# A change to a kernel

A Trainium2 kernel in raw Bass. Each change is traced through the code before it is run; then its result is given, and at the end why.

## The inputs

From the reference program:

~~~python
kernel_name = 'mk_macaron_d1_jaxref_r8_b0f5b7'
~~~

The reference program's inputs, by name, type and shape:

~~~text
L0_attn_x: float32 [16, 256, 128]
L0_attn_W_attn: float32 [128, 384]
L0_attn_b_attn: float32 [384]
L0_attn_W_proj: float32 [128, 128]
L0_attn_b_proj: float32 [128]
L0_ffn_Wg: float32 [16, 128]
L0_ffn_bg: float32 [16]
L0_ffn_Wgu: float32 [16, 128, 256]
L0_ffn_bgu: float32 [16, 256]
L0_ffn_Wd: float32 [16, 128, 128]
L0_ffn_bd: float32 [16, 128]
~~~

## The kernel

This version passes the check below. Parts that the changes do not touch are left out, as marked.

~~~python
from contextlib import ExitStack
import numpy as np
import concourse.bass as bass
from concourse import mybir
F32 = mybir.dt.float32
F32R = mybir.dt.float32r
BF16 = mybir.dt.bfloat16
I32 = mybir.dt.int32
U32 = mybir.dt.uint32
ALU = mybir.AluOpType
ACT = mybir.ActivationFunctionType
AX = mybir.AxisListType
P = 128
B, T, C = 16, 256, 128
N = B * T
NT = N // P
QUAD = 4
NQ = NT // QUAD
GROUPS = ((0, 1), (1, 2), (2, 4), (4, 8))
GROUPS_2 = tuple((q, q + 1) for q in range(NQ))
MERGED = NQ - 2
E, TOPK, F = 16, 2, 128
# ... lines 23 to 30 stand in the diff
TABW = 2 * MOST
LAST = C - 1
UNROLL = 8
DUOS = UNROLL // 2
TURNS = TILES // UNROLL
PAIRS = TILES // 2
TURNS_OF = tuple(((hi - lo) * QUAD * TOPK + E) // UNROLL for lo, hi in SIDE_QUADS)
FIRST_TURN = tuple(sum(TURNS_OF[:p]) for p in range(2 * SIDES + 1))
FIRST_PAIR = tuple(turn * DUOS for turn in FIRST_TURN)
STORED_TURNS = (0, TURNS, 2 * TURNS, 2 * TURNS, 2 * TURNS + TURNS_OF[3])
SENT = TURNS_OF[SIDES] * UNROLL - 1
ALPHA, LIMIT, EPS = 1.702, 7.0, 1e-5
ROUND = 1.5 * 2.0 ** 23
EW = 2 * F + C
WB = EW + C
NEG = -1e30
NEG_BELOW = 1e8
H, D = 16, 8
SCALE = D ** -0.5
GRP = 4
QT = T // P
HALF = P // 2
PARTS = HALF // D
QUARTER = P // 4
MAXP = 2
SLOTS = 4
UNITS = SLOTS * GRP
TURNS_A = B // SLOTS
ROUTED = {
    "stats": (12, 20, 28, 36, 44, 52),
    "rows": (14, 22, 30, 38, 46, 54),
    "logits": (15, 23, 31, 39, 47, 55),
    "best": (21, 29, 37, 45, 53, 57),
    "choice": (22, 30, 38, 46, 54, 58),
    "mask": (22, 30, 38, 46, 54, 58),
# ... lines 66 to 72 stand in the diff
K_U = 306
K_DUMP, K_KEEP, K_ONE = 338, 339, 340
K_Z, K_MQ, K_MK = 342, 470, 598
K_SEL = K_MK + 2 * P
K_EW = K_SEL + 2 * P
K_TOKEN = K_EW + E
K_W = K_TOKEN + TOPK * SENT_TILES
def shape_constants():
    p = np.arange(P)
    k = np.zeros((P, K_W), np.float32)
    k[:, K_ID:K_ID + P] = np.eye(P)
    k[:, K_TRI:K_TRI + P] = p[:, None] < p[None, :]
    k[:, K_E:K_E + E] = np.arange(E)
    k[:, K_EW:K_EW + E] = np.arange(E) * WB
    for g in range(SIDES):
        k[:, K_BASE + g * E:K_BASE + (g + 1) * E] = P + (g * E + np.arange(E)) * REGION
    k[:, K_ROW] = p
    k[:, K_ROW128] = p * P
    e = np.arange(E)
    k[:E, K_U:K_U + E] = e[:, None] <= e[None, :]
    k[:E, K_U + E:K_U + 2 * E] = e[:, None] < e[None, :]
    k[:, K_MQ:K_MQ + P] = np.where(p[None, :] > p[:, None], NEG, 0)
    for half in range(2):
        k[:, K_MK + half * P:K_MK + (half + 1) * P] = np.where(p[None, :] > half * HALF + p[:, None] % HALF, NEG, 0)
    k[:, K_DUMP] = (TOPK * SENT_TILES * P + p).astype(np.int32).view(np.float32)
    k[:, K_KEEP], k[:, K_ONE] = p < LAST, p == LAST
    for n in range(TOPK * SENT_TILES):
        k[:, K_TOKEN + n] = (n * P + p).astype(np.int32).view(np.float32)
    for g in range(2):
        for part in range(MAXP):
            for half in range(2):
                k[half * HALF + part * 2 + g, K_SEL + g * P:K_SEL + (g + 1) * P] = 1
    return k
class Chain:
    def __init__(self, eng, sem):
        self.eng, self.sem, self.count, self.turns = eng, sem, 0, 0
    def mark(self, ins):
        ins.then_inc(self.sem, 1)
        self.count += 1
        return self.count + self.turns
    def wait(self, value=None):
        self.eng.wait_ge(self.sem, self.count + self.turns if value is None else value)
    def begin(self, turn, per_turn):
        self.start, self.per_turn = self.count, per_turn
        self.turns = turn * per_turn
    def end(self, turns):
        assert self.count - self.start == self.per_turn, (self.count - self.start, self.per_turn)
        self.count = self.start + turns * self.per_turn
        self.turns = 0
def build_block(nc, x, w_g, g_last, w_gu, up_last, w_d, b_d, attn_last, b_proj, w_attn, w_proj, konst, out):
    ctx = ExitStack()
    with ctx:
        def sb(name, shape, dt=F32):
            return ctx.enter_context(nc.sbuf_tensor(name, shape, dt))
        def sem(name):
            return ctx.enter_context(nc.semaphore(name))
        banks = ctx.enter_context(nc.psum_tensor("banks", [P, 8, 512], F32))
        bank = [banks[:, i, :] for i in range(8)]
        rows_dram = nc.dram_tensor("rows_by_expert", (P + SIDES * E * REGION, C), F32, kind="Internal").ap()
        stack_dram = [[nc.dram_tensor(f"{n}_by_part{i}", (P, PARTS, QUAD * P), BF16, kind="Internal").ap() for i in range(2)] for n in "qk"]
        results_dram = [nc.dram_tensor(f"results_by_tile{g}", ((TILES - 1) * P, C), F32, kind="Internal").ap() for g in range(SIDES)]
        by_token_dram = nc.dram_tensor("results_by_token", (TOPK * SENT_TILES * P, C), F32, kind="Internal").ap()
        xs = sb("x_resident", [P, QT + NT, C])
        xr = xs[:, QT:, :]
        kc = sb("konst_sb", [P, K_W])
        ident = kc[:, K_ID:K_ID + P]
        tri = sb("tri", [P, P], BF16)
        ones = sb("ones", [P, P], BF16)
        utri = sb("utri", [E, 2 * E], BF16)
        wg = sb("wg", [P, E])
        w_all = sb("w_experts", [P, E * WB])
        zeros = sb("zeros", [P, C])
        bias_in = sb("bias_in", [1, C])
        bias_hi = sb("bias_hi", [1, C], BF16)
        bias_mid = sb("bias_mid", [1, C], BF16)
        bias_lo = sb("bias_lo", [1, C], BF16)
        bias3 = sb("bias3", [3, C], BF16)
        by_token = sb("by_token", [P, NT * TOPK * C])
        VW = 6 * 2 * D
        vz = by_token[:, 0:SLOTS * QT * GRP * VW].rearrange("p (a w) -> p a w", w=VW)
# ... lines 153 to 165 left out
        macc = sb("macc", [P, 2 * (NQ + SIDES), E], BF16)
# ... lines 167 to 235 left out
        def side_of(f, q):
            return int(q >= SIDE_QUADS[2 * f][1])
# ... lines 238 to 270 left out
        def reads_until(n):
            return sum(at <= n for step in ("logits", "ranks") for at in ROUTED[step]) + 2 * (n >= TABLE_COUNTS) + (n >= TABLE_SUMS)
# ... lines 273 to 279 left out
        s_vec = sem("s_vec")
# ... lines 281 to 288 left out
        s_mask = sem("s_mask")
# ... lines 290 to 292 left out
        s_count = sem("s_count")
# ... lines 294 to 393 left out
        def _(sp):
# ... lines 395 to 444 left out
            for f in range(2):
# ... lines 446 to 451 left out
                sp.wait_ge(s_scat[0], 16 * TOPK * QUAD * (QSIDE + f * SIDE_QUADS[2][1]))
# ... lines 453 to 462 left out
                sp.wait_ge(s_scat[1], 16 * TOPK * QUAD * (QSIDE + f * (NQ - SIDE_QUADS[2][1])))
# ... lines 464 to 470 left out
            for q in range(SIDE_QUADS[2][1]):
# ... lines 472 to 479 left out
        def _(pool):
# ... lines 481 to 493 left out
            def gather(q, to, done, those, paces=None):
                for j in those:
# ... lines 496 to 498 left out
                    pool.indirect_dma_start(
                        out=to[:, j, :], out_offset=None,
                        in_=results_dram[q // QSIDE], in_offset=bass.IndirectOffsetOnAxis(ap=tilepos[:, c:c + 1], axis=0)).then_inc(done, 16)
            def gather_pair(x, those, paces):
                if x % QSIDE == 0 and those[0] == 0:
                    stored(x // QSIDE)
# ... lines 505 to 541 left out
            def scatter(f, those, paces=None):
                for j in those:
# ... lines 544 to 546 left out
                    if f == 1 and side_of(f, q) == 0:
                        i, choice = j % QUAD, j // QUAD % TOPK
                        c = (q * QUAD + i) * TOPK + choice
                        if i == 0:
# ... lines 551 to 554 left out
                            ids = K_TOKEN + choice * SENT_TILES + q * QUAD
# ... lines 556 to 562 left out
            def send(tile):
                t, u = tile // UNROLL, tile % UNROLL
                pool.wait_ge(s_ysb[u // 2], FIRST_TURN[SIDES] + t + 1)
                pool.indirect_dma_start(
                    out=by_token_dram, out_offset=bass.IndirectOffsetOnAxis(ap=token_of(t, u), axis=0),
                    in_=result_of(tile), in_offset=None,
                    bounds_check=TOPK * SENT_TILES * P - 1, oob_is_err=False).then_inc(s_sent if t else s_sent_first, 16)
            def of_quads(lo, hi):
                return range(lo * QUAD * TOPK, hi * QUAD * TOPK)
            for f in range(2):
# ... lines 573 to 644 left out
                else:
# ... lines 646 to 652 left out
                    for q in range(SIDE_QUADS[2][1], NQ):
# ... lines 654 to 740 left out
        def _(act):
# ... lines 742 to 763 left out
            for f in range(2):
# ... lines 765 to 768 left out
                def weigh_tokens():
                    act.wait_ge(s_mask, (f + 1) * NQ)
# ... lines 771 to 950 left out
        def _(dve):
# ... lines 952 to 959 left out
            for f in range(2):
# ... lines 961 to 1017 left out
                def spread_mask(q):
# ... lines 1019 to 1024 left out
                    nc.vector.tensor_tensor(macc[:, before(f, q) + 1, :], macc[:, before(f, q), :], msum[:, q, :], ALU.add).then_inc(s_mask, 1)
# ... lines 1026 to 1055 left out
                def router(t, s, reading):
                    n = t * UNITS + s
                    if reading:
# ... lines 1059 to 1064 left out
                        if n == TABLE_COUNTS:
                            table_counts(2)
                        if n == TABLE_SUMS:
# ... lines 1068 to 1126 left out
                def in_tiles(p):
                    g = p % SIDES
                    lo, hi = SIDE_QUADS[p]
# ... lines 1130 to 1151 left out
                if f == 0:
# ... lines 1153 to 1170 left out
                    for q in range(NQ):
# ... lines 1172 to 1177 left out
                        if q < 2:
                            stats(QSIDE + 2 * q)
                            stats(QSIDE + 2 * q + 1)
# ... lines 1181 to 1184 left out
                        if q == QSIDE - 1:
                            table(0)
                        if q >= QSIDE:
                            adjust(q - QSIDE)
# ... lines 1189 to 1474 left out
                    tokens_first(steps.divide)
                if steps.project is not None:
                    channels_first(steps.project)
                if small:
                    pe.wait_ge(a_mT, n + 2)
                    small_products(n)
                elif steps.max_next:
                    max_T(*after(t, s, 1))
                weights(t, s, after(t, s, 2) if steps.scores_next else None)
                if steps.x is not None:
                    rows_T(steps.x)
                if s0 > 0:
                    weigh_values(*after(t0, s0 - 1, 0))
                if steps.project is not None:
                    project_out(steps.project)
                if routed(n, "rows") is not None:
                    bank7_read(t, s)
                    turn_rows(routed(n, "rows"))
            def units():
                late_scores(0, 0)
                early_scores(0, 0)
                late_scores(0, 1)
                max_T(0, 0)
                early_scores(0, 1)
                for k in range(DUOS):
                    pe.wait_ge(s_ysb[k], 2 * TURNS)
                pe.wait_ge(a_xT, 2)
                attention_units(unit)
                weigh_values(TURNS_A - 1, UNITS - 1)
                bank7_free(TURNS_A - 1, UNITS - 1)
            def last_batch(at):
                if at == 0:
                    tokens_first(B - 1)
                if at == 1:
                    channels_first(B - 1)
                if at == 2:
                    project_out(B - 1)
                if at == 4:
                    pe.wait_ge(a_x2, B + 1)
            return first_pair, units, last_batch
        @block.tensor
        def _(pe):
            pe.wait_ge(s_const, 48)
            pe.wait_ge(s_setup, 2)
            for f in range(2):
                def transposes(q):
                    pe.wait_ge(s_xn, f * NQ + q + 1)
                    if q >= 2:
                        pe.wait_ge(s_xnT, f * NQ + q - 1)
                    to = turn_bank(f, q)
                    for i in range(QUAD):
                        last = nc.tensor.transpose(to[:, i * P:(i + 1) * P], rows_of(f, q)[:, i, :], ident)
                    last.then_inc(s_xnTp, 1)
                def logits(q):
                    pe.wait_ge(s_xnT, f * NQ + q + 1)
                    if q >= 2:
                        pe.wait_ge(s_mask, f * NQ + q - 1)
                    for i in range(QUAD):
                        last = nc.tensor.matmul(logits_bank(f, q)[:, i * E:(i + 1) * E], xnT_of(f, q)[:, i * P:(i + 1) * P], wg[:, :],
                                                start=True, stop=True)
                    last.then_inc(s_logit, 1)
                def ranks(q):
                    pe.wait_ge(s_mask, f * NQ + q + 1)
                    if q >= 2:
                        pe.wait_ge(s_pos, f * NQ + q - 1)
                    o = ranks_bank(f, q)
                    nc.tensor.matmul(o, tri[:, :], mask[:, QUAD * q:QUAD * q + QUAD, :].rearrange("p n e -> p (n e)"), start=True, stop=False)
                    for i in range(QUAD - 1):
                        n = QUAD - 1 - i
                        nc.tensor.matmul(o[:, (i + 1) * E:].rearrange("p (n e) -> p n e", n=n), ones[:, :],
                                         mask[:, QUAD * q + i, :].unsqueeze(1).to_broadcast([P, n, E]), start=False, stop=False)
                    nc.tensor.matmul(o.rearrange("p (n e) -> p n e", n=QUAD), ones[:, :],
                                     macc[:, before(f, q), :].unsqueeze(1).to_broadcast([P, QUAD, E]), start=False, stop=True).then_inc(s_rank, 1)
                def small_products(n):
                    if routed(n, "logits") is not None:
                        logits(routed(n, "logits"))
                    if routed(n, "ranks") is not None:
                        ranks(routed(n, "ranks"))
                    if n == TABLE_COUNTS:
                        counts(2)
                    if n == TABLE_SUMS:
                        sums(2)
                def counts(p):
                    of_side = macc[:, before(f, SIDE_QUADS[p][1] - 1) + 1, :]
                    nc.tensor.matmul(counts_bank(p)[0:E, 0:P], of_side, ones[:, :], start=True, stop=True)
                    nc.tensor.matmul(counts_bank(p)[:, P:P + E], ones[:, :], of_side, start=True, stop=True).then_inc(s_count, 1)
                def sums(p):
                    pe.wait_ge(s_ntile, p + 1)
                    nc.tensor.matmul(cum_bank(p), ntile[:, :], utri[:, :], start=True, stop=True).then_inc(s_cum, 1)
                if f == 0:
                    first_pair, units, last_batch = attention_tensor(pe, small_products, transposes)
                else:
                    units()
                def table(p):
                    counts(p)
                    sums(p)
                    pe.wait_ge(s_table, p + 1)
                if f == 0:
                    for q in range(NQ):
                        transposes(q)
                        logits(q)
                        if q == 0 or q > 1 and q != QSIDE:
                            ranks(max(q - 1, 0))
                        if q == QSIDE - 1:
                            ranks(q)
                            table(0)
                    ranks(NQ - 1)
                    table(1)
                def last_groups(p, t, k):
                    if p != SIDES:
                        return
                    at = t * DUOS + k
                    if at == 0:
                        transposes(MERGED)
                    if at == 1:
                        logits(MERGED)
                    last_batch(at)
                    if at == 3:
                        ranks(MERGED)
                    if at == 5:
                        transposes(MERGED + 1)
                    if at == 6:
                        logits(MERGED + 1)
                    if at == 8:
                        ranks(MERGED + 1)
                        counts(3)
                    if at == 11:
                        sums(3)
                def turn_x(p, t, k):
                    for i in range(tiles_in(p, t, k)):
                        loads = FIRST_TURN[p] - p * (2 * k + i == UNROLL - 1)
                        pe.wait_ge(s_xt[2 * k + i], loads * 16 + (t * 16 + 16))
                    for i in range(tiles_in(p, t, k)):
                        last = nc.tensor.transpose(bank[k % 2][:, i * P:(i + 1) * P], x_tile(p, t, 2 * k + i), ident)
                    last.then_inc(s_xTp, 1)
                def gate_up(p, t, k):
                    pe.wait_ge(s_w, FIRST_PAIR[p] + (t * DUOS + (k + 1)))
                    pe.wait_ge(s_xT, FIRST_PAIR[p] + (t * DUOS + (k + 1)))
                    beyond_first(pe, s_gated, FIRST_PAIR[p] + (t * DUOS + (k - 1)))
                    for i in range(tiles_in(p, t, k)):
                        for which in range(2):
                            for h in range(2):
                                at = which * 2 * P + i * P
                                last = nc.tensor.matmul(bank[2 + k % 2][h * HALF:(h + 1) * HALF, at:at + P],
                                                        w_tile[:, 2 * k + i, which * F + h * HALF:which * F + (h + 1) * HALF],
                                                        xT[:, k % 2, i * P:(i + 1) * P], start=True, stop=True)
                    last.then_inc(s_gu, 1)
                def down(p, t, k):
                    pe.wait_ge(s_gated, FIRST_PAIR[p] + (t * DUOS + (k + 1)))
                    beyond_first(pe, s_ysb[(k + 2) % DUOS], FIRST_TURN[p] + (t + k // 2))
                    n = tiles_in(p, t, k)
                    for i in range(n):
                        for h in range(2):
                            last = nc.tensor.matmul(bank[6 + k % 2][h * HALF:(h + 1) * HALF, i * C:(i + 1) * C],
                                                    gT[:, k, i * P + h * HALF:i * P + (h + 1) * HALF],
                                                    w_tile[:, 2 * k + i, 2 * F:EW], start=i == 0, stop=i == n - 1)
                    last.then_inc(s_y, 1)
                expert_passes(pe, f, (1, turn_x), (2, gate_up), (4, down), hook=first_pair if f == 0 else last_groups)
class Steps:
    def __init__(self, t, s):
        v, j = s // GRP, s % GRP
        b = t * SLOTS + v
        last = isinstance(t, int) and t == TURNS_A - 1
        half = v // 2
        self.half = 1 - half
        def pair(ahead):
# ... lines 1641 to 1750 left out
~~~

## The check

Each version is built for the chip and then run in the instruction-level simulator with its race detector on. The run must end, and the outputs must be finite and agree with the reference within bounds. A version can fail by a data race, a semaphore race, a deadlock, NaN or inf, wrong values, a read of memory that it has not written, or a refusal by the build. The simulator fills memory that was never written with NaN and refuses most reads of bytes that still belong to an earlier tile. The race detector takes semaphore waits and drains, with what follows from them, as order. Queue order serves between TensorE's matmuls and transposes, except in the row-tile case below; on another engine it does not order a compute instruction's write after an earlier compute instruction's read, whatever the distance. It also counts as data races, when nothing orders them, two engines on one PSUM bank and 32-partition quadrant, reads included; two matmuls from different row tiles of one tiling mode into one bank and quadrant; and two Pool instructions in which different Q7 cores both read or both write the same 16 partitions, the cores being counted from each operand's start partition. A wait on an engine's compute instruction covers its earlier compute instructions. Most reads of SBUF or PSUM bytes last written under another tensor's name are refused, padding included.

## Change 1, to the kernel above

~~~diff
--- before.py
+++ after.py
@@ -23,8 +23,8 @@
 SIDES = 2
 QSIDE = NQ // SIDES
 TSIDE = NT // SIDES
-SIDE_QUADS = ((0, QSIDE), (QSIDE, NQ), (0, 5), (5, NQ))
-SENT_TILES = 5 * QUAD
+SIDE_QUADS = ((0, QSIDE), (QSIDE, NQ), (0, 6), (6, NQ))
+SENT_TILES = 6 * QUAD
 REGION = max(hi - lo for lo, hi in SIDE_QUADS) * QUAD * P + P
 TILES = TSIDE * TOPK + E
 MOST = max((hi - lo) * QUAD * TOPK + E for lo, hi in SIDE_QUADS)
@@ -66,7 +66,7 @@
     "ranks": (25, 33, 41, 49, 57, 60),
     "positions": (26, 34, 42, 50, 58, 61),
 }
-TABLE_COUNTS, TABLE_SUMS = 56, 59
+TABLE_COUNTS, TABLE_SUMS = 59, 61
 LAST_STATS, LAST_ROWS = 60, 62
 K_ID, K_TRI = 0, 128
 K_E, K_BASE, K_ROW, K_ROW128 = 256, 272, 304, 305
~~~

### Trace

1. Hunks.
 - `SIDE_QUADS`: pass 2 becomes quads 0..5, pass 3 becomes 6..7. It feeds `TURNS_OF`, `FIRST_TURN`, `FIRST_PAIR`, `STORED_TURNS`, `MOST`, `TABW`, `SENT`, `REGION`, the `s_scat` waits, `macc` indices and the SP and Pool quad loops.
 - `SENT_TILES` 20 to 24: `K_W`, `K_DUMP`, `K_TOKEN`, `by_token_dram`, `bounds_check`.
 - `TABLE_COUNTS, TABLE_SUMS` 56, 59 to 59, 61: the attention units at which `counts(2)`, `sums(2)` and their DVE readers stand.

2. Derived numbers. `MOST` goes from 5*8+16=56 to 6*8+16=64, and `TABW` from 112 to 128. `TURNS_OF` goes from (6,6,7,5) to (6,6,8,4). Every entry is a whole number, so no tile is dropped by `// UNROLL`. `FIRST_TURN` becomes (0,6,12,20,24); the total stays 24. `STORED_TURNS` becomes (0,6,12,12,16). `SENT` becomes 63: 47 full tiles plus at most 16 partial ones is 63, so leaving out the last tile still loses no row.

3. DRAM sizes. `REGION` is 24*128+128 = 3200 rows, and one expert can take at most 3072 tokens of pass 2. `rows_dram` follows, with P+32*3200 = 102528 rows, and its offsets stay exact in fp32. `by_token_dram` has 2*24*128 = 6144 rows. Ids `K_TOKEN + choice * SENT_TILES + q * QUAD` for q=5, choice=1 cover tiles 44..47, the last ones. The dump id is 6144+p, above `bounds_check` 6143, so it is skipped as intended. `results_dram[1]` has 47 tiles and pass 3 has 32. These bounds close.

4. Constants. `K_W` gains 8 columns, 32 bytes per partition. `K_TOKEN` is the last field, so no other moves. The table buffers sized by `MOST`/`TABW` are left out, so a total cannot be formed; growth from 56 to 64 columns is small.

5. Scatter waits, f=1: side 0 asks for 16*2*4*(4+6)=1280, side 1 for 128*(4+2)=768. `side_of(1,5)` is now `int(5 >= 6)`=0, so quad 5 moves from one count to the other, and both totals keep agreeing: 10 and 6 quads. SP handles sent quads 0..5 and Pool handles 6,7, complementary sets.

6. Does `turn_x` still wait for the right loads? At p=3, t=0, slots 0..6 need (20+1)*16; slot 7 needs (20-3+1)*16, with one skip per earlier pass. Pass 2 contributes 8 and pass 3 contributes 4, as `FIRST_TURN` says. `gate_up` at p=3 uses 20*4=80 pairs. Closed.

7. Routing of quads. `ROUTED` has six entries, quads 0..5; `MERGED`=6, so quads 6 and 7 run in `last_groups` during p=2. Pass 2 now needs exactly the six quads routed in the attention, and pass 3 exactly the other two. `counts(3)` at pair 8 follows `ranks(7)`, whose wait is `s_mask` >= 16. `sums(3)` at pair 11 is within 32 pairs.

8. Small products near the end: `logits(5)` at 55, `ranks(4)` 57, `counts(2)` 59, `ranks(5)` 60, `sums(2)` 61. No two share a unit. `reads_until` gives 6+5+2=13 at 59, 14 at 60, 15 at 61, so reads stay in step with products. `sums(2)` waits `s_ntile` >= 3, which follows `table_counts(2)` at 59. No cycle shows: `ranks(5)` at 60 needs mask 5 from 58 and `s_pos` >= 12, i.e. positions 3 from 50.

9. Does `counts(2)` read a finished prefix? It reads `macc[:, before(1, 5) + 1, :]`, written by `spread_mask(5)` with the increment to 14, scheduled at unit 58. `counts` has no `s_mask` wait. `ranks(5)`, which waits for 14, comes at 60, after it; `logits(5)` waits only 12 and `ranks(4)` only 13. The remaining printed guard is `pe.wait_ge(a_mT, n + 2)`, 61 at n=59.

10. The old version had the same shape: `counts(2)` at 56 read quad 4's prefix (value 13) before `ranks(4)` at 57, with mask 4 at 54. So a transitive order through `a_mT` or the scores must have carried it, with two units of distance; now there is one. The wait asks for the transposed maximum of unit 60, one ahead of 59. If DVE's contribution to that follows its unit-58 router work, the mask is covered; the DVE order is left out. The question stays open but leans to covered, since that contribution concerns a unit two after 58.

11. Precision: `macc` in bf16 holds per-partition counts of at most 24, `ntile` at most 24; bf16 holds such integers exactly. The PSUM sums are fp32.

12. Weighing: every printed size, id and wait follows the new split. The riskiest access is the PE read of quad 5's `macc` prefix at unit 59, held only by `pe.wait_ge(a_mT, n + 2)`; a failure there would be a data race. The forecast is a pass, with that race as the chief alternative.

Verdict before the run: it passes the check (chance of passing: 66 in 100).

### Result

The version failed with a data race.

~~~text
RaceCondition: Single-core race (core 0)
WRITE(macc) without proper synchronization with prior op READ(macc) which is PE instruction #3609, but this WRITE is only synchronized with PE instructions through #3591.
Prior Instruction I-14130 :  PE Matmult out=[dt.float32@banks_set+384:[[4096, 128], [1, 16]]] in=[dt.bfloat16@macc_set+256:[[320, 128], [1, 16]], dt.bfloat16@ones_set:[[128, 128], [1, 128]]] start_tensor_calc=True stop_tensor_calc=True tile_size=(128, 128) tile_position=(0, 0)  update:S[s_count]++1
Current Instruction I-8106 : DVE TensorTensor wait:S[s_vec]>=573 out=[dt.bfloat16@macc_set+256:[[320, 128], [1, 16]]] in=[dt.bfloat16@macc_set+240:[[320, 128], [1, 16]], dt.float32@msum_set+80:[[128, 128], [1, 16]]] op=AluOpType.add  update:S[s_mask]++1
~~~

## Trying a fix

Step 9 already found this fault. The read is `counts(2)`'s second matmul, PE #3609, on `macc_set+256`, prefix 16 of 16 columns. The write is quad 5's addition in `spread_mask` (`msum_set+80`), ordered only after PE #3591. The wait on `a_mT` does not cover it; `counts` needs `s_mask` at 14.

~~~diff
--- before.py
+++ after.py
@@ -1556,4 +1556,5 @@
                         sums(2)
                 def counts(p):
+                    pe.wait_ge(s_mask, f * NQ + SIDE_QUADS[p][1])
                     of_side = macc[:, before(f, SIDE_QUADS[p][1] - 1) + 1, :]
                     nc.tensor.matmul(counts_bank(p)[0:E, 0:P], of_side, ones[:, :], start=True, stop=True)
~~~

`counts(2)` now waits for `s_mask` 14, the increment of the very write in the message. The other calls wait for 4, 8 and 16, which their preceding `ranks` already require. The new risk is a deadlock, if the DVE work before unit 58's mask needs a PE product from after the small products of unit 59. `ranks(5)` at 60 has the same wait, so likely not. Left-out table code may still hide a second fault. Chance of passing: 77 in 100.

The patched version passed the check.

The run confirms that a wait for `s_mask` 14 before `counts(2)` closes the race, and that the build and simulator show no deadlock; the patched version was not run on a chip. The patch cures the fault and keeps the whole change, including `TABLE_COUNTS` at 59. The waits for 4, 8 and 16 at the other calls repeat what `ranks` already asked. PE gives up reaching `counts(2)` before quad 5's mask is summed.

## Why change 1 failed

An engine that reads what another engine writes needs a wait that is satisfied only once the write is done, directly or through a chain of waits; being scheduled one unit later is no order. The check takes only semaphore waits and drains, with what follows from them, as order between PE and DVE. In the passing kernel the same lines were likely protected by the `a_mT` wait, with two units between mask and count; its producer is not printed.

A chip could be harmed: the Trainium skill's architecture overview says engines run in parallel and unsynchronised access to the same memory is a real hazard. Where the read comes before the write, the counts are made from whatever the slot held, not from the running sum over quads 0 to 5 (not run).

The trace in hindsight. Steps 9 and 10 reached the right pair, then step 10 went wrong: "The question stays open but leans to covered". It leaned on DVE's contribution to the maximum of unit 60 coming after its unit-58 router work, because 60 is two after 58, although it had itself noted that the DVE order is left out and that the distance from mask to count fell from two units to one. The run shows that this wait did not cover the write, and the passing code's order at two units was no evidence for one.

The `a_mT` wait names the maximum, not `s_mask`, and no printed line ties it to the mask. Step 12 named the race as the chief alternative, but should have ranked it first.

Steps 5, 7 and 8 hold: the scatter totals, the routing of quads and the unit numbers follow the new split, and the patched version passed with them unchanged.

To carry over. When a scheduled read is moved closer to its producer, find the semaphore wait, or the chain of waits, that cannot pass before that producer's write is done; an order that held with a wider gap proves nothing for the narrower one.
